# A change to a kernel

A Trainium2 kernel in raw Bass. Each change is traced through the code before it is run; then its result is given, and at the end why.

## The inputs

From the reference program:

~~~python
kernel_name = 'mk_recurrent_d1_jaxref_r8_6560c7'
~~~

The reference program's inputs, by name, type and shape:

~~~text
L0_attn_x: float32 [8, 512, 128]
L0_attn_Wq: float32 [8, 128, 128]
L0_attn_bq: float32 [8, 128]
L0_attn_Wk: float32 [8, 128, 128]
L0_attn_bk: float32 [8, 128]
L0_attn_Wv: float32 [8, 128, 128]
L0_attn_bv: float32 [8, 128]
L0_attn_Wo: float32 [8, 128, 128]
L0_attn_bo: float32 [8, 128]
L0_attn_g1: float32 [8, 128]
L0_attn_be1: float32 [8, 128]
L0_attn_g2: float32 [8, 128]
L0_attn_be2: float32 [8, 128]
L0_attn_W1: float32 [8, 128, 512]
L0_attn_c1: float32 [8, 512]
L0_attn_W2: float32 [8, 512, 128]
L0_attn_c2: float32 [8, 128]
L0_attn_gf: float32 [128]
L0_attn_bef: float32 [128]
L0_ffn_ln_g: float32 [128]
L0_ffn_ln_b: float32 [128]
L0_ffn_bn_g: float32 [128]
L0_ffn_bn_b: float32 [128]
L0_ffn_bn_mean: float32 [128]
L0_ffn_bn_var: float32 [128]
L0_ffn_Wr: float32 [128, 8]
L0_ffn_br: float32 [8]
L0_ffn_W_down: float32 [8, 128, 64]
L0_ffn_b_down: float32 [8, 64]
L0_ffn_W_up: float32 [8, 64, 128]
L0_ffn_b_up: float32 [8, 128]
~~~

## The kernel

This version passes the check below. Parts that the changes do not touch are left out, as marked.

~~~python
import concourse.bass as bass
from concourse import mybir
from contextlib import ExitStack
P = 128
EPS = 1e-5
DEN_EPS = 1e-6
def build(nc, x, Wq, bq, Wk, bk, Wv, bv, Wo, bo, g1, be1, g2, be2, W1, c1, W2, c2, gf, bef,
          ln_g, ln_b, bn_g, bn_b, bn_mean, bn_var, Wr, br, W_down, b_down, W_up, b_up, out):
    F32 = mybir.dt.float32
    F32R = mybir.dt.float32r
    I32 = mybir.dt.int32
    ALU = mybir.AluOpType
    ACT = mybir.ActivationFunctionType
    AX = mybir.AxisListType
    SEQS, S, D = x.shape
    L = Wq.shape[0]
    F = W1.shape[2]
    FC = F // P
    DH = D // 16
    UNITS = L * SEQS
    TT = S // P
# ... lines 22 to 25 left out
    with ExitStack() as ctx:
        def sb(name, shape, dt=F32):
            return ctx.enter_context(nc.sbuf_tensor(name, shape, dt))
# ... lines 29 to 32 left out
        ident = sb("ident", [P, P])
# ... lines 34 to 38 left out
        eps_col = sb("eps_col", [P, 1])
# ... lines 40 to 49 left out
        C_LN_G, C_LN_B, C_BN_G, C_BN_B, C_BN_MEAN, C_BN_VAR, C_GF, C_BEF = range(8)
# ... lines 51 to 54 left out
        z_hi = sb("z_hi", [P, SEQS, S], F32R)
        z_lo = sb("z_lo", [P, SEQS, S], F32R)
# ... lines 57 to 68 left out
        cg2_hi = sb("cg2_hi", [P, D], F32R)
        cg2_lo = sb("cg2_lo", [P, D], F32R)
# ... lines 71 to 86 left out
        c1_f = sb("c1_f", [P, FC])
        colb = sb("colb", [P, FC + 2])
        cb2 = sb("cb2", [P, 1])
# ... lines 90 to 106 left out
        hc2 = sb("hc2", [P, S])
        sq2 = sb("sq2", [P, S])
        sq2_hi = sb("sq2_hi", [P, S], F32R)
        sq2_lo = sb("sq2_lo", [P, S], F32R)
        lnv1 = sb("lnv1", [P, S])
        lnv2 = sb("lnv2", [P, S])
        rstd1 = sb("rstd1", [P, S])
        rstd2 = sb("rstd2", [P, S])
# ... lines 115 to 117 left out
        z2 = sb("z2", [P, S])
        hid = sb("hid", [P, FC, S])
        hid_hi = sb("hid_hi", [P, FC, S], F32R)
        hid_lo = sb("hid_lo", [P, FC, S], F32R)
        kv_ps = [ps(f"kv_ps{i}", [P, TT // 2, 2 * D]) for i in range(2)]
        q_ps = ps("q_ps", [P, S])
        small_ps = ps("small_ps", [P, 512])
        KV_KSUM, KVT, KVO = small_ps[:, 0:P + 1], small_ps[:, 2 * P:3 * P], small_ps[:, 3 * P:4 * P]
        BIAS, COLB = small_ps[:, 0:2 * P], small_ps[:, 2 * P:2 * P + 8]
        att_ps = ps("att_ps", [P, S])
        up_ps = [ps(f"up_ps{i}", [P, S]) for i in range(2)]
        down_ps = ps("down_ps", [P, S])
        names = """const_ready vec_in ffn_vec_in row_in cols_ps cols_ready lv_ready ffn_cols_ps ffn_cols_ready
            bn_stats stats ln_x_s r_x_ready r_x_sq v_xn_ready r_xn_ready r_f_ready
            xn xn_ps xn_hi zf zf_ps zf_fm_s bn_ln bn_rstd bn_chain logit_ps logit softmax_e gate_diag
            gate_ps gate_bc_ready routed expert_in e_down e_hid_s e_up gated
            raw_loaded sp_waited att_fold ffn_fold wqkv_split cg2_split wo_ready w1_split ffnw_split
            attb_ps ffnb_ps attb_ready cb1_ready c1_ready cb2_ready
# ... lines 136 to 142 stand in the diff
        def load_layer(sp, l):
# ... lines 144 to 147 left out
            sp.dma_start(raw_bkv[0:1, 0:D], bk[l:l + 1, :] if isinstance(l, int) else bk[bass.ds(l, 1), :]).then_inc(s["raw_loaded"], 16)
            sp.dma_start(raw_bkv[0:1, D:2 * D], bv[l:l + 1, :] if isinstance(l, int) else bv[bass.ds(l, 1), :]).then_inc(s["raw_loaded"], 16)
# ... lines 150 to 175 left out
        def dve_split_wqkv(dve, l, wait_free):
            dve.wait_ge(s["att_fold"], l * ATT_STEPS + 6)
            if wait_free:
                dve.wait_ge(s["qproj"], l * SEQS)
                dve.wait_ge(s["kvproj"], l * SEQS * 2)
            nc.vector.tensor_copy(wqkv_hi[:, :], fold_att[:, :]).then_inc(s["wqkv_split"], 1)
            dve.wait_ge(s["wqkv_split"], l * 2 + 1)
            nc.vector.tensor_tensor(wqkv_lo[:, :], fold_att[:, :], wqkv_hi[:, :].bitcast(F32),
                                    ALU.subtract).then_inc(s["wqkv_split"], 1)
# ... lines 185 to 214 left out
        def dve_fold_ffn_first(dve, l, wait_free):
# ... lines 216 to 267 left out
        def pe_fold_biases(pe, l, wait_free):
# ... lines 269 to 289 left out
        e_hid = sb("e_hid", [HID + 1, 2, S])
# ... lines 291 to 293 left out
        r_x = sb("r_x", [P, SEQS * TT])
        v_xn = sb("v_xn", [P, SEQS * TT])
        r_xn = sb("r_xn", [P, SEQS * TT])
        r_f = sb("r_f", [P, SEQS * TT])
        xn_tm = hid[:, 2:4, :]
        zf_tm = hid[:, 0:2, :]
        zf_fm = gate_tm[:, :, :, :].rearrange("p b s d -> p b (s d)")
        zf_sum = sb("zf_sum", [P, SEQS])
        bn_v = sb("bn_v", [P, 2])
# ... lines 303 to 308 left out
        CONSTS = 14
# ... lines 310 to 318 stand in the diff
                if b % 2 == 0:
                    dve.wait_ge(x_in[b // 2], 16)
                for t in range(TT):
                    nc.vector.bn_stats(st[:, b * TT + t, :], x_tm[:, b, t, :]).then_inc(s["bn_stats"], 1)
            for i in range(b0 * TT, b1 * TT):
                dve.wait_ge(s["bn_stats"], i + 1)
                nc.vector.bn_aggr(mv[:, i, :], st[:, i, :]).then_inc(s["stats"], 1)
        def dve_stats_of_xn(dve, g):
            i0, i1 = STATS_GROUPS[g][0] * TT, STATS_GROUPS[g][1] * TT
            dve.wait_ge(s["r_x_ready"], g + 1)
            nc.vector.tensor_tensor(v_xn[:, i0:i1], r_x[:, i0:i1], r_x[:, i0:i1], ALU.mult).then_inc(s["r_x_sq"], 1)
            dve.wait_ge(s["r_x_sq"], g + 1)
            nc.vector.tensor_tensor(v_xn[:, i0:i1], v_xn[:, i0:i1], mv[:, i0:i1, 1], ALU.mult).then_inc(s["v_xn_ready"], 1)
        def dve_r_f(dve, g):
            i0, i1 = STATS_GROUPS[g][0] * TT, STATS_GROUPS[g][1] * TT
            dve.wait_ge(s["r_xn_ready"], g + 1)
            nc.vector.tensor_tensor(r_f[:, i0:i1], r_xn[:, i0:i1], r_x[:, i0:i1], ALU.mult).then_inc(s["r_f_ready"], 1)
        def act_rstd_x(act, g):
            i0, i1 = STATS_GROUPS[g][0] * TT, STATS_GROUPS[g][1] * TT
            act.wait_ge(s["stats"], i1)
            nc.scalar.activation(ln_x[:, i0:i1], mv[:, i0:i1, 1], ACT.Ln, bias=eps_col[:, :]).then_inc(s["ln_x_s"], 1)
            act.wait_ge(s["ln_x_s"], 2 * g + 1)
            nc.scalar.activation(r_x[:, i0:i1], ln_x[:, i0:i1], ACT.Exp, scale=-0.5).then_inc(s["r_x_ready"], 1)
            act.wait_ge(s["v_xn_ready"], g + 1)
# ... lines 343 to 348 stand in the diff
            for t in range(TT):
# ... lines 350 to 373 stand in the diff
                i = b * TT + t
                nc.gpsimd.tensor_scalar(zf_tm[:, b % 2, t * D:(t + 1) * D], x_tm[:, b, t, :], mv[:, i, 0:1],
                                        r_f[:, i:i + 1], ALU.subtract, ALU.mult).then_inc(s["zf"], 1)
        def pe_zf_transpose(pe, b):
            pe.wait_ge(s["zf"], TT * (b + 1))
            if b >= 1:
                pe.wait_ge(s["zf_fm_s"], b)
            else:
                pe.wait_ge(s["ffn_cols_ready"], 1)
            for t in range(TT):
                last = nc.tensor.transpose(down_ps[:, t * P:(t + 1) * P], zf_tm[:, b % 2, t * D:(t + 1) * D], ident[:, :])
            last.then_inc(s["zf_ps"], 1)
        def act_zf_fm(act, b):
            act.wait_ge(s["zf_ps"], b + 1)
            nc.scalar.activation(zf_fm[:, b, :], down_ps[:, :], ACT.Identity,
                                 scale=ffn_cols[:, C_LN_G:C_LN_G + 1], bias=ffn_cols[:, C_LN_B:C_LN_B + 1],
                                 accum_out=zf_sum[:, b:b + 1]).then_inc(s["zf_fm_s"], 1)
# ... lines 391 to 464 left out
        def pe_expert_down(pe, b):
            if b == 0:
                pe.wait_ge(s["expert_in"], SEQS * 64)
            if b >= 2:
                pe.wait_ge(s["e_hid_s"], b - 1)
            if b == 1:
                pe.wait_ge(s["cbf_ready"], 1)
            bank = small_ps if b % 2 else q_ps
            nc.tensor.matmul(bank[0:HID, :], ew_down[:, b, :], zf_fm[:, b, :], start=True, stop=True).then_inc(s["e_down"], 1)
        def dve_expert_relu(dve, b):
            dve.wait_ge(s["e_down"], b + 1)
            if b >= 2:
                dve.wait_ge(s["e_up"], b - 1)
            bank = small_ps if b % 2 else q_ps
            nc.vector.tensor_scalar(e_hid[0:HID, b % 2, :], bank[0:HID, :], eb_down[:, b:b + 1], 0.0,
                                    ALU.add, ALU.max).then_inc(s["e_hid_s"], 1)
        def pe_expert_up(pe, b):
            pe.wait_ge(s["e_hid_s"], b + 1)
            if b >= 2:
                pe.wait_ge(s["gated"], b - 1)
            for t in range(TT):
                last = nc.tensor.matmul(kv_ps[b % 2][:, t // 2, (t % 2) * D:(t % 2 + 1) * D],
                                        e_hid[:, b % 2, t * P:(t + 1) * P], ew_up[:, b, :], start=True, stop=True)
            last.then_inc(s["e_up"], 1)
        def act_expert_silu(act, b):
# ... lines 490 to 492 left out
            nc.scalar.activation(gate_tm[:, b, :, :], kv_ps[b % 2][:, :, :], ACT.Silu,
                                 scale=gate_bc[:, b:b + 1]).then_inc(s["gated"], 1)
        def dve_final_fold_1(dve):
            dve.wait_ge(s["cg2_split"], L * 2)
            nc.vector.tensor_scalar(fold_cg2[:, :], centre[:, :], layer_vecs[:, L, V_G2P:V_G2P + 1], None,
                                    ALU.mult).then_inc(s["fin_fold"], 1)
            dve.wait_ge(s["att_done"], UNITS)
            dve.wait_ge(s["fin_fold"], 1)
            nc.vector.tensor_copy(cg2_hi[:, :], fold_cg2[:, :]).then_inc(s["fin_fold"], 1)
            dve.wait_ge(s["fin_fold"], 2)
            nc.vector.tensor_tensor(cg2_lo[:, :], fold_cg2[:, :], cg2_hi[:, :].bitcast(F32),
                                    ALU.subtract).then_inc(s["fin_fold"], 1)
        def pe_final_bias(pe):
            pe.wait_ge(s["kvo_sb"], UNITS)
            nc.tensor.matmul(COLB[:, 0:1], centre[:, :], layer_vecs[:, L, V_BE2P:V_BE2P + 1],
                             start=True, stop=True).then_inc(s["cbf_ps"], 1)
# ... lines 509 to 531 stand in the diff
            if w >= 2:
                pe.wait_ge(s["fin_ln_s"], w - 1)
            nc.tensor.matmul(fin_var_ps[w % 2][:, :], mean_f32[:, :], fin_sq[:, w % 2, :],
                             start=True, stop=True).then_inc(s["fin_var"], 1)
        def act_final_rstd(act, w):
            act.wait_ge(s["fin_var"], w + 1)
            if w >= 1:
# ... lines 539 to 552 stand in the diff
                                    ffn_cols[:, C_BEF:C_BEF + 1], ALU.mult, ALU.add).then_inc(s["fin_y"], 1)
        def pe_final_transpose(pe, w):
            pe.wait_ge(s["fin_y"], w + 1)
            if w >= 2:
                pe.wait_ge(s["fin_gated"], w - 1)
            for t in range(TT):
                last = nc.tensor.transpose(fin_out_ps[w % 2][:, t * P:(t + 1) * P],
                                           fin_zb[:, w % 2, t * P:(t + 1) * P], ident[:, :])
            last.then_inc(s["fin_out_ps"], 1)
        def dve_final_gate(dve, w):
            dve.wait_ge(s["fin_out_ps"], w + 1)
            nc.vector.tensor_tensor(gate_tm[:, w], fin_out_ps[w % 2][:, :].rearrange("p (t d) -> p t d", d=D), gate_tm[:, w],
                                    ALU.mult).then_inc(s["fin_gated"], 1)
# ... lines 566 to 568 left out
        def three_pass(dst, w_hi, w_lo, a_hi, a_lo, start, stop):
            nc.tensor.matmul(dst, w_hi, a_hi, start=start, stop=False)
            nc.tensor.matmul(dst, w_lo, a_hi, start=False, stop=False)
            return nc.tensor.matmul(dst, w_hi, a_lo, start=False, stop=stop)
        def is_unit(u):
            return not isinstance(u, int) or 0 <= u < UNITS
        def after_first(u):
            return not isinstance(u, int) or u > 0
        def p_is_not(p, n):
            return not isinstance(p, int) or p != n
        def is_layer(l):
# ... lines 580 to 586 stand in the diff
                a_hi, a_lo = z_hi[:, b, t * P:(t + 1) * P], z_lo[:, b, t * P:(t + 1) * P]
                dst = kv_ps[half][:, t % 2, :]
                nc.tensor.matmul(dst, a_hi, wqkv_hi[:, D:3 * D], start=True, stop=False)
                nc.tensor.matmul(dst, a_hi, wqkv_lo[:, D:3 * D], start=False, stop=False)
                last = nc.tensor.matmul(dst, a_lo, wqkv_hi[:, D:3 * D], start=False, stop=True)
            last.then_inc(s["kvproj"], 1)
# ... lines 593 to 597 left out
        def pe_kv_ksum(pe, u, half):
# ... lines 599 to 602 left out
            for t in (2 * half, 2 * half + 1):
                last = nc.tensor.matmul(KV_KSUM, k_phi[:, t, :], kv1[:, t, D:2 * D + 1], start=(t == 0), stop=(t == TT - 1))
            if half == 1:
                last.then_inc(s["kv_ps"], 1)
        def pe_kv_transpose(pe, u):
            pe.wait_ge(s["kvblk"], u + 1)
            nc.tensor.transpose(KVT, kv_blk[:, :], ident[:, :]).then_inc(s["kvt_ps"], 1)
        def pe_kvo_den(pe, u):
# ... lines 611 to 613 left out
            if is_unit(u - 1):
# ... lines 615 to 620 stand in the diff
            pe.wait_ge(s["kvo_sb"], u + 1)
            pe.wait_ge(s["qn"], u + 1)
            nc.tensor.matmul(att_ps[:, :], kvo[:, :], q_n[:, :], start=False, stop=True).then_inc(s["att_done"], 1)
        def pe_var2(pe, u):
            if is_unit(u + 1):
                pe.wait_ge(s["gelu"], (u + 2) * FC - 1)
            pe.wait_ge(s["sq2lo_s"], u + 1)
            nc.tensor.matmul(up_ps[0][:, :], mean_mat[:, :], sq2_hi[:, :], start=True, stop=False)
            nc.tensor.matmul(up_ps[0][:, :], mean_mat[:, :], sq2_lo[:, :], start=False, stop=True).then_inc(s["var2"], 1)
# ... lines 630 to 635 left out
        def pe_up(pe, u, b, chunks):
# ... lines 637 to 644 left out
            for j in chunks:
                if j >= 2:
                    pe.wait_ge(s["gelu"], u * FC + j - 1)
                three_pass(up_ps[j % 2][:, :], w1_hi[:, j * P:(j + 1) * P], w1_lo[:, j * P:(j + 1) * P],
                           z1_hi[:, b % 2, :], z1_lo[:, b % 2, :], True, True).then_inc(s["up"], 1)
        def pe_down(pe, u, b):
            if after_first(u):
                pe.wait_ge(s["hc2_s"], u)
            three_pass(down_ps[:, :], cg1_hi[:, :], cg1_lo[:, :], z1_hi[:, b % 2, :], z1_lo[:, b % 2, :], True, False)
            for j in range(FC):
                pe.wait_ge(s["hid_lo_s"], u * FC + j + 1)
# ... lines 656 to 662 stand in the diff
                if b == 2:
                    pe.wait_ge(s["w1_split"], l * 2 + 2)
                pe_up(pe, p - 2, b, (0, 1))
# ... lines 666 to 686 left out
            if att:
# ... lines 688 to 693 stand in the diff
                pe_down(pe, p - 2, b)
            if att:
                if b == 0:
                    pe.wait_ge(s["cg2_split"], l * 2 + 2)
# ... lines 698 to 728 stand in the diff
                    act.wait_ge(s["z1_s"], p - 1)
                nc.scalar.activation(rstd1[:, :], lnv1[:, :], ACT.Exp, scale=-0.5).then_inc(s["rstd1_s"], 1)
            if att:
                act.wait_ge(s["den_ps"], p + 1)
                nc.scalar.activation(den[:, :], up_ps[1][:, :], ACT.Ln, bias=den_eps_col[:, :]).then_inc(s["den_sb"], 1)
# ... lines 734 to 736 left out
                nc.scalar.activation(rden[:, :], den[:, :], ACT.Exp, scale=-1.0).then_inc(s["rden_s"], 1)
            if proj:
                act.wait_ge(s["kmin"], p + 2)
                if after_first(p + 1):
                    act.wait_ge(s["kphi"], p + 1)
                nc.scalar.activation(k_exp[:, :, :], k_min[:, :, :], ACT.Exp, bias=neg1_col[:, :]).then_inc(s["kexp"], 1)
                act.wait_ge(s["qmin"], p + 2)
                if after_first(p + 1):
                    act.wait_ge(s["qphi"], p + 1)
# ... lines 746 to 758 stand in the diff
                    act.wait_ge(s["cb1_ready"], l + 1)
                if after_first(p):
                    act.wait_ge(s["sq1lo_s"], p)
                nc.scalar.activation(sq1[:, :], att_ps[:, :], ACT.Square, bias=cb1[:, :]).then_inc(s["sq1_s"], 1)
        def dve_kv_bias(dve, u):
            if after_first(u):
                dve.wait_ge(s["kv_ps"], u)
# ... lines 766 to 780 left out
        def dve_k_phi(dve, u, between=None):
# ... lines 782 to 795 left out
        def dve_blocks(dve, u):
            dve.wait_ge(s["kv_ps"], u + 1)
            if after_first(u):
                dve.wait_ge(s["den_ps"], u)
# ... lines 800 to 805 stand in the diff
        def dve_kvt(dve, u):
            dve.wait_ge(s["kvt_ps"], u + 1)
            if after_first(u):
                dve.wait_ge(s["kvo_ps"], u)
            nc.vector.tensor_copy(kvT_blk[:, :], KVT).then_inc(s["kvt_sb"], 1)
        def dve_kvo(dve, u):
            dve.wait_ge(s["kvo_ps"], u + 1)
# ... lines 813 to 829 stand in the diff
                    dve.wait_ge(s["var1"], p - 1)
                nc.vector.tensor_copy(sq1_hi[:, :], sq1[:, :]).then_inc(s["sq1hi_s"], 1)
# ... lines 832 to 844 stand in the diff
            if ffn:
                dve_hid_hi(dve, u, (2,))
            if att:
                dve_kvt(dve, p)
            if ffn:
                dve_hid_hi(dve, u, (3,))
# ... lines 851 to 860 stand in the diff
                dve.wait_ge(s["rstd1_s"], p)
                if after_first(p - 1):
                    dve.wait_ge(s["z1lo_s"], p - 1)
# ... lines 864 to 871 stand in the diff
                dve.wait_ge(s["z1_s"], p)
                if is_unit(p - 3):
                    dve.wait_ge(s["down"], p - 2)
                nc.vector.tensor_copy(z1_hi[:, (b - 1) % 2, :], z1[:, :]).then_inc(s["z1hi_s"], 1)
            if att and b == 0 and folded:
# ... lines 877 to 882 stand in the diff
                    dve.wait_ge(s["att_done"], p)
                nc.vector.tensor_tensor(q_n[:, :], q_phi[:, :], rden[:, :], ALU.mult).then_inc(s["qn"], 1)
# ... lines 885 to 887 left out
            elif att:
# ... lines 889 to 892 left out
            if b == SEQS - 3 and fold:
                dve_fold_att_first(dve, l + 1, True)
                dve_fold_ffn_first(dve, l + 1, True)
            if b == SEQS - 2 and fold:
                dve_split_wqkv(dve, l + 1, True)
            if b == SEQS - 1 and fold and att:
# ... lines 899 to 935 stand in the diff
                def load_x(i):
                    sp.dma_start(x_tm[:, 2 * i:2 * i + 2, :, :], x_dram[:, 2 * i:2 * i + 2]).then_inc(x_in[i], 16)
                load_x(0)
                for i, v in enumerate((bq, bo, g1, be1, g2, be2, c2)):
                    sp.dma_start(vec_rows[i * L:(i + 1) * L, :], v).then_inc(s["vec_in"], 16)
# ... lines 941 to 978 left out
            def _(pool):
# ... lines 980 to 996 left out
                nc.gpsimd.tensor_tensor(centre[:, :], ident[:, :], mean_f32[:, :], ALU.subtract).then_inc(c, 1)
# ... lines 998 to 1004 left out
                    pool_period(pool, 0, b)
# ... lines 1006 to 1033 stand in the diff
                        pe_period(pe, l, b)
# ... lines 1035 to 1076 stand in the diff
                        act_period(act, l, b)
# ... lines 1078 to 1090 stand in the diff
                        act_final_rstd(act, k - 1)
            @block.vector
            def _(dve):
                dve_stats(dve, 0)
                dve_stats_of_xn(dve, 0)
                dve_xn(dve, 0)
                dve_r_f(dve, 0)
                dve_cols(dve)
# ... lines 1099 to 1152 stand in the diff
def kernel(**inputs):
    import numpy as np
# ... lines 1155 to 1167 left out
~~~

## The check

Each version is built for the chip and then run in the instruction-level simulator with its race detector on. The run must end, and the outputs must be finite and agree with the reference within bounds. A version can fail by a data race, a semaphore race, a deadlock, NaN or inf, wrong values, a read of memory that it has not written, or a refusal by the build. The simulator fills memory that was never written with NaN and refuses most reads of bytes that still belong to an earlier tile. The race detector takes semaphore waits and drains, with what follows from them, as order. Queue order serves between TensorE's matmuls and transposes, except in the row-tile case below; on another engine it does not order a compute instruction's write after an earlier compute instruction's read, whatever the distance. It also counts as data races, when nothing orders them, two engines on one PSUM bank and 32-partition quadrant, reads included; two matmuls from different row tiles of one tiling mode into one bank and quadrant; and two Pool instructions in which different Q7 cores both read or both write the same 16 partitions, the cores being counted from each operand's start partition. A wait on an engine's compute instruction covers its earlier compute instructions. Most reads of SBUF or PSUM bytes last written under another tensor's name are refused, padding included.

## Change 1, to the kernel above

~~~diff
--- before.py
+++ after.py
@@ -136,7 +136,7 @@
             kvproj qproj kv_biased kmin kexp kexpm1 kphi qmin qexp qexpm1 qphi
             kv_ps ksumblk kvblk kvt_ps kvt_sb kvo_ps kvo_sb den_ps den_sb rden_s qn att_done
             sq1_s sq1hi_s sq1lo_s var1 lnv1_s rstd1_s z1_s z1hi_s z1lo_s
-            up gelu hid_hi_s hid_lo_s down hc2_s sq2_s sq2hi_s sq2lo_s var2 lnv2_s rstd2_s z2_s z2hi_s state
+            up gelu hid_hi_s hid_lo_s down hc2_s sq2_s sq2hi_s sq2lo_s var2 lnv2_s rstd2_s z2_s z2hi_s state x_state
             fin_fold cbf_ps cbf_ready fin_h fin_sq_s fin_var fin_ln_s fin_rstd_s fin_z fin_y fin_out_ps
             fin_gated y_ready out_sent""".split()
         s = {n: sem(n) for n in names}
@@ -310,9 +310,9 @@
         cbf = sb("cbf", [P, 1])
         fin_sq = sb("fin_sq", [P, 2, S])
         fin_ln = sb("fin_ln", [P, S])
-        fin_rstd = sb("fin_rstd", [P, S])
+        fin_rstd = sb("fin_rstd", [P, 2, S])
         fin_zb = sb("fin_zb", [P, 2, S])
-        STATS_GROUPS = ((0, 2), (2, SEQS))
+        STATS_GROUPS = [(i, i + 2) for i in range(0, SEQS, 2)]
         def dve_stats(dve, g):
             b0, b1 = STATS_GROUPS[g]
             for b in range(b0, b1):
@@ -343,6 +343,7 @@
             nc.scalar.activation(ln_x[:, i0:i1], v_xn[:, i0:i1], ACT.Ln, bias=eps_col[:, :]).then_inc(s["ln_x_s"], 1)
             act.wait_ge(s["ln_x_s"], 2 * g + 2)
             nc.scalar.activation(r_xn[:, i0:i1], ln_x[:, i0:i1], ACT.Exp, scale=-0.5).then_inc(s["r_xn_ready"], 1)
+        LATE_XN = range(4, SEQS)
         def dve_xn(dve, b):
             if b >= 2:
                 dve.wait_ge(s["xn_ps"], b - 1)
@@ -350,24 +351,27 @@
                 i = b * TT + t
                 nc.vector.tensor_scalar(xn_tm[:, b % 2, t * D:(t + 1) * D], x_tm[:, b, t, :], mv[:, i, 0:1],
                                         r_x[:, i:i + 1], ALU.subtract, ALU.mult).then_inc(s["xn"], 1)
+        def xn_bank(b):
+            return att_ps if b in LATE_XN else up_ps[0]
         def pe_xn_transpose(pe, b):
             pe.wait_ge(s["xn"], TT * (b + 1))
-            if b >= 1:
-                pe.wait_ge(s["state"], b)
+            if b in LATE_XN:
+                pe.wait_ge(s["z1_s"], b - 3)
+            elif b >= 1:
+                pe.wait_ge(s["x_state"], b)
             for t in range(TT):
-                last = nc.tensor.transpose(up_ps[0][:, t * P:(t + 1) * P], xn_tm[:, b % 2, t * D:(t + 1) * D], ident[:, :])
+                last = nc.tensor.transpose(xn_bank(b)[:, t * P:(t + 1) * P], xn_tm[:, b % 2, t * D:(t + 1) * D], ident[:, :])
             last.then_inc(s["xn_ps"], 1)
         def act_xn_hi(act, b):
             act.wait_ge(s["xn_ps"], b + 1)
-            nc.scalar.activation(z_hi[:, b, :], up_ps[0][:, :], ACT.Identity).then_inc(s["xn_hi"], 1)
+            nc.scalar.activation(z_hi[:, b, :], xn_bank(b)[:, :], ACT.Identity).then_inc(s["xn_hi"], 1)
         def dve_xn_lo(dve, b):
             dve.wait_ge(s["xn_hi"], b + 1)
-            nc.vector.tensor_tensor(z_lo[:, b, :], up_ps[0][:, :], z_hi[:, b, :].bitcast(F32),
-                                    ALU.subtract).then_inc(s["state"], 1)
+            nc.vector.tensor_tensor(z_lo[:, b, :], xn_bank(b)[:, :], z_hi[:, b, :].bitcast(F32),
+                                    ALU.subtract).then_inc(s["x_state"], 1)
         def pool_zf(pool, b):
-            for g in range(2):
-                if b == STATS_GROUPS[g][0]:
-                    pool.wait_ge(s["r_f_ready"], g + 1)
+            if b % 2 == 0:
+                pool.wait_ge(s["r_f_ready"], b // 2 + 1)
             if b >= 2:
                 pool.wait_ge(s["zf_ps"], b - 1)
             for t in range(TT):
@@ -509,23 +513,25 @@
         def dve_final_bias(dve):
             dve.wait_ge(s["cbf_ps"], 1)
             nc.vector.tensor_copy(cbf[:, :], COLB[:, 0:1]).then_inc(s["cbf_ready"], 1)
-        fin_h_ps = kv_ps
+        fin_h_ps = (kv_ps[0][:, :, :].rearrange("p a b -> p (a b)"), kv_ps[1][:, :, :].rearrange("p a b -> p (a b)"), down_ps[:, :])
         fin_var_ps = (q_ps, small_ps)
         fin_out_ps = (att_ps, up_ps[1])
         def pe_final_centre(pe, w):
-            pe.wait_ge(s["state"], UNITS + w + 1)
+            pe.wait_ge(s["state"], UNITS - SEQS + w + 1)
             if w == 0:
                 pe.wait_ge(s["fin_fold"], 3)
                 pe.wait_ge(s["gated"], SEQS)
-            if w >= 2:
-                pe.wait_ge(s["fin_z"], w - 1)
-            three_pass(fin_h_ps[w % 2][:, :, :], cg2_hi[:, :], cg2_lo[:, :], z_hi[:, w, :], z_lo[:, w, :],
+            if w == 2:
+                pe.wait_ge(s["hc2_s"], UNITS)
+            if w >= 3:
+                pe.wait_ge(s["fin_z"], w - 2)
+            three_pass(fin_h_ps[w % 3], cg2_hi[:, :], cg2_lo[:, :], z_hi[:, w, :], z_lo[:, w, :],
                        True, True).then_inc(s["fin_h"], 1)
         def act_final_square(act, w):
             act.wait_ge(s["fin_h"], w + 1)
             if w >= 2:
                 act.wait_ge(s["fin_var"], w - 1)
-            nc.scalar.activation(fin_sq[:, w % 2, :], fin_h_ps[w % 2][:, :, :], ACT.Square,
+            nc.scalar.activation(fin_sq[:, w % 2, :], fin_h_ps[w % 3], ACT.Square,
                                  bias=cbf[:, :]).then_inc(s["fin_sq_s"], 1)
         def pe_final_var(pe, w):
             pe.wait_ge(s["fin_sq_s"], w + 1)
@@ -539,14 +545,14 @@
                 act.wait_ge(s["fin_rstd_s"], w)
             nc.scalar.activation(fin_ln[:, :], fin_var_ps[w % 2][:, :], ACT.Ln, bias=eps_col[:, :]).then_inc(s["fin_ln_s"], 1)
             act.wait_ge(s["fin_ln_s"], w + 1)
-            if w >= 1:
-                act.wait_ge(s["fin_z"], w)
-            nc.scalar.activation(fin_rstd[:, :], fin_ln[:, :], ACT.Exp, scale=-0.5).then_inc(s["fin_rstd_s"], 1)
+            if w >= 2:
+                act.wait_ge(s["fin_z"], w - 1)
+            nc.scalar.activation(fin_rstd[:, w % 2, :], fin_ln[:, :], ACT.Exp, scale=-0.5).then_inc(s["fin_rstd_s"], 1)
         def dve_final_z(dve, w):
             dve.wait_ge(s["fin_rstd_s"], w + 1)
             if w >= 2:
                 dve.wait_ge(s["fin_out_ps"], w - 1)
-            nc.vector.scalar_tensor_tensor(fin_zb[:, w % 2, :], fin_h_ps[w % 2][:, :, :].rearrange("p a b -> p (a b)"), cbf[:, :], fin_rstd[:, :],
+            nc.vector.scalar_tensor_tensor(fin_zb[:, w % 2, :], fin_h_ps[w % 3], cbf[:, :], fin_rstd[:, w % 2, :],
                                            ALU.add, ALU.mult).then_inc(s["fin_z"], 1)
             dve.wait_ge(s["fin_z"], w + 1)
             nc.vector.tensor_scalar(fin_zb[:, w % 2, :], fin_zb[:, w % 2, :], ffn_cols[:, C_GF:C_GF + 1],
@@ -580,7 +586,10 @@
             return not isinstance(l, int) or l < L
         def pe_kv(pe, u, b, half):
             if half == 0:
-                pe.wait_ge(s["state"], u + 1)
+                if isinstance(u, int) and u < SEQS:
+                    pe.wait_ge(s["x_state"], u + 1)
+                else:
+                    pe.wait_ge(s["state"], u - SEQS + 1)
                 if after_first(u):
                     pe.wait_ge(s["kv_biased"], u * 2)
             for t in (2 * half, 2 * half + 1):
@@ -615,6 +624,8 @@
                 pe.wait_ge(s["lnv1_s"], u)
             nc.tensor.matmul(up_ps[1][:, :], ksum_blk[:, :], q_phi[:, :], start=True, stop=True).then_inc(s["den_ps"], 1)
         def pe_att(pe, u, b):
+            if isinstance(u, int) and u + 3 in LATE_XN:
+                pe.wait_ge(s["x_state"], u + 4)
             if after_first(u):
                 pe.wait_ge(s["z1_s"], u)
             three_pass(att_ps[:, :], cg2_hi[:, :], cg2_lo[:, :], z_hi[:, b, :], z_lo[:, b, :], True, False)
@@ -656,7 +667,7 @@
                 last = three_pass(down_ps[:, :], w2_hi[:, j, :], w2_lo[:, j, :], hid_hi[:, j, :], hid_lo[:, j, :],
                                   False, j == FC - 1)
             last.then_inc(s["down"], 1)
-        def pe_period(pe, l, b):
+        def pe_period(pe, l, b, between=None):
             p = l * SEQS + b
             att, ffn, ln1, ln2, proj = is_unit(p), is_unit(p - 2), is_unit(p - 1), is_unit(p - 3), is_unit(p + 1)
             if ffn:
@@ -688,6 +699,8 @@
                 if b == 0:
                     pe.wait_ge(s["wo_ready"], l + 1)
                 pe_kvo_den(pe, p)
+            if between:
+                between()
             if ffn:
                 if b == 2:
                     pe.wait_ge(s["ffnw_split"], l * 4 + 4)
@@ -698,31 +711,42 @@
                 pe_att(pe, p, b)
             if b == SEQS - 2 and is_layer(l + 1):
                 pe_fold_biases(pe, l + 1, True)
-        def act_period(act, l, b):
+        def act_gelu(act, u, chunks):
+            for j in chunks:
+                act.wait_ge(s["up"], u * FC + j + 1)
+                if after_first(u):
+                    act.wait_ge(s["hid_lo_s"], (u - 1) * FC + j + 1)
+                nc.scalar.activation(hid[:, j, :], up_ps[j % 2][:, :], ACT.Gelu,
+                                     bias=c1_f[:, j:j + 1]).then_inc(s["gelu"], 1)
+        def act_ln_var2(act, v):
+            act.wait_ge(s["var2"], v + 1)
+            nc.scalar.activation(lnv2[:, :], up_ps[0][:, :], ACT.Ln, bias=eps_col[:, :]).then_inc(s["lnv2_s"], 1)
+        def act_rstd2(act, v):
+            act.wait_ge(s["lnv2_s"], v + 1)
+            if after_first(v):
+                act.wait_ge(s["z2_s"], v)
+            nc.scalar.activation(rstd2[:, :], lnv2[:, :], ACT.Exp, scale=-0.5).then_inc(s["rstd2_s"], 1)
+        def act_hc2(act, u):
+            act.wait_ge(s["down"], u + 1)
+            if after_first(u):
+                act.wait_ge(s["z2_s"], u)
+            nc.scalar.activation(hc2[:, :], down_ps[:, :], ACT.Identity, bias=cb2[:, :]).then_inc(s["hc2_s"], 1)
+        def act_period(act, l, b, between=None):
             p = l * SEQS + b
             att, ffn, ln1, ln2, proj = is_unit(p), is_unit(p - 2), is_unit(p - 1), is_unit(p - 3), is_unit(p + 1)
             u, v = p - 2, p - 3
             if ffn:
                 if b == 2:
                     act.wait_ge(s["c1_ready"], l + 1)
-                for j in range(FC):
-                    act.wait_ge(s["up"], u * FC + j + 1)
-                    if after_first(u):
-                        act.wait_ge(s["hid_lo_s"], (u - 1) * FC + j + 1)
-                    nc.scalar.activation(hid[:, j, :], up_ps[j % 2][:, :], ACT.Gelu,
-                                         bias=c1_f[:, j:j + 1]).then_inc(s["gelu"], 1)
+                act_gelu(act, u, range(FC))
                 nc.scalar.preload_act_table_set("natural_log_exp_and_others")
             if ln2:
-                act.wait_ge(s["var2"], v + 1)
-                nc.scalar.activation(lnv2[:, :], up_ps[0][:, :], ACT.Ln, bias=eps_col[:, :]).then_inc(s["lnv2_s"], 1)
+                act_ln_var2(act, v)
             if ln1:
                 act.wait_ge(s["var1"], p)
                 nc.scalar.activation(lnv1[:, :], up_ps[1][:, :], ACT.Ln, bias=eps_col[:, :]).then_inc(s["lnv1_s"], 1)
             if ln2:
-                act.wait_ge(s["lnv2_s"], v + 1)
-                if after_first(v):
-                    act.wait_ge(s["z2_s"], v)
-                nc.scalar.activation(rstd2[:, :], lnv2[:, :], ACT.Exp, scale=-0.5).then_inc(s["rstd2_s"], 1)
+                act_rstd2(act, v)
             if ln1:
                 act.wait_ge(s["lnv1_s"], p)
                 if after_first(p - 1):
@@ -746,13 +770,12 @@
                 nc.scalar.activation(q_exp[:, :], q_min[:, :], ACT.Exp).then_inc(s["qexp"], 1)
             if att and is_unit(p - 1) and p_is_not(p, 1):
                 nc.scalar.preload_act_table_set("gelu_and_others")
+            if between:
+                between()
             if ffn:
-                act.wait_ge(s["down"], u + 1)
                 if b == 2:
                     act.wait_ge(s["cb2_ready"], l + 1)
-                if after_first(u):
-                    act.wait_ge(s["z2_s"], u)
-                nc.scalar.activation(hc2[:, :], down_ps[:, :], ACT.Identity, bias=cb2[:, :]).then_inc(s["hc2_s"], 1)
+                act_hc2(act, u)
             if att:
                 act.wait_ge(s["att_done"], p + 1)
                 if b == 0:
@@ -800,6 +823,8 @@
             nc.vector.tensor_scalar(ksum_blk[:, :], head_mask[:, :], KV_KSUM[:, D:D + 1], None, ALU.mult).then_inc(s["ksumblk"], 1)
             nc.vector.tensor_tensor(kv_blk[:, :], KV_KSUM[:, 0:D], head_mask[:, :], ALU.mult).then_inc(s["kvblk"], 1)
         def dve_hid_hi(dve, u, chunks):
+            if after_first(u):
+                dve.wait_ge(s["down"], u)
             for j in chunks:
                 dve.wait_ge(s["gelu"], u * FC + j + 1)
                 nc.vector.tensor_copy(hid_hi[:, j, :], hid[:, j, :]).then_inc(s["hid_hi_s"], 1)
@@ -813,17 +838,27 @@
             if after_first(u):
                 dve.wait_ge(s["att_done"], u)
             nc.vector.tensor_copy(kvo[:, :], KVO).then_inc(s["kvo_sb"], 1)
-        def dve_period(dve, l, b):
+        def dve_sq2_hi(dve, v):
+            dve.wait_ge(s["sq2_s"], v + 1)
+            if after_first(v):
+                dve.wait_ge(s["var2"], v)
+            nc.vector.tensor_copy(sq2_hi[:, :], sq2[:, :]).then_inc(s["sq2hi_s"], 1)
+        def dve_z2(dve, v):
+            dve.wait_ge(s["rstd2_s"], v + 1)
+            if after_first(v):
+                dve.wait_ge(s["state"], v)
+            nc.vector.tensor_tensor(z2[:, :], hc2[:, :], rstd2[:, :], ALU.mult).then_inc(s["z2_s"], 1)
+        def dve_z2_hi(dve, v, b):
+            dve.wait_ge(s["z2_s"], v + 1)
+            nc.vector.tensor_copy(z_hi[:, b, :], z2[:, :]).then_inc(s["z2hi_s"], 1)
+        def dve_period(dve, l, b, early=None, between=None):
             p = l * SEQS + b
             att, ffn, ln1, ln2, proj = is_unit(p), is_unit(p - 2), is_unit(p - 1), is_unit(p - 3), is_unit(p + 1)
             u, v = p - 2, p - 3
             fold = is_layer(l + 1)
             folded = not isinstance(l, int) or 0 < l < L
             if ln2:
-                dve.wait_ge(s["sq2_s"], v + 1)
-                if after_first(v):
-                    dve.wait_ge(s["var2"], v)
-                nc.vector.tensor_copy(sq2_hi[:, :], sq2[:, :]).then_inc(s["sq2hi_s"], 1)
+                dve_sq2_hi(dve, v)
             if ln1:
                 dve.wait_ge(s["sq1_s"], p)
                 if after_first(p - 1):
@@ -832,13 +867,13 @@
                 dve.wait_ge(s["sq1hi_s"], p)
                 nc.vector.tensor_tensor(sq1_lo[:, :], sq1[:, :], sq1_hi[:, :].bitcast(F32),
                                         ALU.subtract).then_inc(s["sq1lo_s"], 1)
+            if early:
+                early()
             if b == 0 and folded:
                 dve_split_cg2(dve, l, True)
             if b == 2 and folded:
                 dve_split_ffn(dve, l, True)
             if ffn:
-                if after_first(u):
-                    dve.wait_ge(s["down"], u)
                 dve_hid_hi(dve, u, (0, 1))
             if att:
                 dve_blocks(dve, p)
@@ -851,10 +886,7 @@
             if proj:
                 dve_kv_bias(dve, p + 1)
             if ln2:
-                dve.wait_ge(s["rstd2_s"], v + 1)
-                if after_first(v):
-                    dve.wait_ge(s["state"], v + SEQS)
-                nc.vector.tensor_tensor(z2[:, :], hc2[:, :], rstd2[:, :], ALU.mult).then_inc(s["z2_s"], 1)
+                dve_z2(dve, v)
             if proj:
                 dve_k_min(dve, p + 1)
             if ln1:
@@ -864,8 +896,7 @@
                 nc.vector.scalar_tensor_tensor(z1[:, :], att_ps[:, :], cb1[:, :], rstd1[:, :],
                                                ALU.add, ALU.mult).then_inc(s["z1_s"], 1)
             if ln2:
-                dve.wait_ge(s["z2_s"], v + 1)
-                nc.vector.tensor_copy(z_hi[:, (b - 3) % SEQS, :], z2[:, :]).then_inc(s["z2hi_s"], 1)
+                dve_z2_hi(dve, v, (b - 3) % SEQS)
             if proj:
                 dve_q_min(dve, p + 1)
             if ln1:
@@ -877,6 +908,8 @@
                 nc.vector.tensor_copy(cb1[:, :], colb[:, 0:1]).then_inc(s["cb1_ready"], 1)
             if b == 2 and folded:
                 dve_fold_cb2(dve, l, True)
+            if between:
+                between()
             if att:
                 dve.wait_ge(s["rden_s"], p + 1)
                 if after_first(p):
@@ -899,37 +932,45 @@
                 dve_fold_wo(dve, l + 1, True)
             if b == SEQS - 2 and fold:
                 dve_fold_att_biases(dve, l + 1, True)
+        def pool_sq2_lo(pool, v):
+            pool.wait_ge(s["sq2hi_s"], v + 1)
+            if after_first(v):
+                pool.wait_ge(s["var2"], v)
+            nc.gpsimd.tensor_tensor(sq2_lo[:, :], sq2[:, :], sq2_hi[:, :].bitcast(F32),
+                                    ALU.subtract).then_inc(s["sq2lo_s"], 1)
+        def pool_hid_lo(pool, u):
+            if after_first(u):
+                pool.wait_ge(s["down"], u)
+            for j in range(FC):
+                pool.wait_ge(s["hid_hi_s"], u * FC + j + 1)
+                nc.gpsimd.tensor_tensor(hid_lo[:, j, :], hid[:, j, :], hid_hi[:, j, :].bitcast(F32),
+                                        ALU.subtract).then_inc(s["hid_lo_s"], 1)
+        def pool_z2_lo(pool, v, b):
+            pool.wait_ge(s["z2hi_s"], v + 1)
+            nc.gpsimd.tensor_tensor(z_lo[:, b, :], z2[:, :], z_hi[:, b, :].bitcast(F32),
+                                    ALU.subtract).then_inc(s["state"], 1)
+        def pool_sq2(pool, u):
+            pool.wait_ge(s["hc2_s"], u + 1)
+            if after_first(u):
+                pool.wait_ge(s["sq2lo_s"], u)
+            nc.gpsimd.tensor_tensor(sq2[:, :], hc2[:, :], hc2[:, :], ALU.mult).then_inc(s["sq2_s"], 1)
         def pool_period(pool, l, b):
             p = l * SEQS + b
             ffn, ln1, ln2 = is_unit(p - 2), is_unit(p - 1), is_unit(p - 3)
             u, v = p - 2, p - 3
             if ln2:
-                pool.wait_ge(s["sq2hi_s"], v + 1)
-                if after_first(v):
-                    pool.wait_ge(s["var2"], v)
-                nc.gpsimd.tensor_tensor(sq2_lo[:, :], sq2[:, :], sq2_hi[:, :].bitcast(F32),
-                                        ALU.subtract).then_inc(s["sq2lo_s"], 1)
+                pool_sq2_lo(pool, v)
             if ffn:
-                if after_first(u):
-                    pool.wait_ge(s["down"], u)
-                for j in range(FC):
-                    pool.wait_ge(s["hid_hi_s"], u * FC + j + 1)
-                    nc.gpsimd.tensor_tensor(hid_lo[:, j, :], hid[:, j, :], hid_hi[:, j, :].bitcast(F32),
-                                            ALU.subtract).then_inc(s["hid_lo_s"], 1)
+                pool_hid_lo(pool, u)
             if ln1:
                 pool.wait_ge(s["z1hi_s"], p)
                 nc.gpsimd.tensor_tensor(z1_lo[:, (b - 1) % 2, :], z1[:, :], z1_hi[:, (b - 1) % 2, :].bitcast(F32),
                                         ALU.subtract).then_inc(s["z1lo_s"], 1)
             if ln2:
-                pool.wait_ge(s["z2hi_s"], v + 1)
-                nc.gpsimd.tensor_tensor(z_lo[:, (b - 3) % SEQS, :], z2[:, :], z_hi[:, (b - 3) % SEQS, :].bitcast(F32),
-                                        ALU.subtract).then_inc(s["state"], 1)
+                pool_z2_lo(pool, v, (b - 3) % SEQS)
             if ffn:
-                pool.wait_ge(s["hc2_s"], u + 1)
-                if after_first(u):
-                    pool.wait_ge(s["sq2lo_s"], u)
-                nc.gpsimd.tensor_tensor(sq2[:, :], hc2[:, :], hc2[:, :], ALU.mult).then_inc(s["sq2_s"], 1)
-        LAST_STEP_BEFORE = 3
+                pool_sq2(pool, u)
+        LAST_STEP_BEFORE = 2
         with nc.Block() as block:
             @block.sync
             def _(sp):
@@ -1006,28 +1047,37 @@
                 with pool.Fori(1, L - 1) as l:
                     for b in range(SEQS):
                         pool_period(pool, l, b)
-                for b in range(SEQS + 3):
+                for b in range(SEQS + 1):
                     pool_period(pool, L - 1 + b // SEQS, b % SEQS)
+                pool_hid_lo(pool, UNITS - 1)
+                pool_sq2_lo(pool, UNITS - 2)
+                pool_z2_lo(pool, UNITS - 2, SEQS - 2)
+                pool_sq2(pool, UNITS - 1)
+                pool_sq2_lo(pool, UNITS - 1)
+                pool_z2_lo(pool, UNITS - 1, SEQS - 1)
                 for w in range(SEQS):
                     pool_final_residual(pool, w)
             @block.tensor
             def _(pe):
                 pe_cols(pe)
                 pe_xn_transpose(pe, 0)
+                pe_fold_biases(pe, 0, False)
                 pe_period(pe, -1, SEQS - 1)
-                pe_fold_biases(pe, 0, False)
                 pe_xn_transpose(pe, 1)
                 pe_period(pe, 0, 0)
                 pe_ffn_cols(pe)
-                for b in range(2, SEQS):
-                    pe_zf_transpose(pe, b - 2)
-                    pe_xn_transpose(pe, b)
-                pe_zf_transpose(pe, SEQS - 2)
-                pe_zf_transpose(pe, SEQS - 1)
-                pe_period(pe, 0, 1)
+                pe_xn_transpose(pe, 2)
+                pe_xn_transpose(pe, 3)
+                for b in range(4):
+                    pe_zf_transpose(pe, b)
+                pe_period(pe, 0, 1, lambda: pe_xn_transpose(pe, 4))
+                for b in range(4, SEQS):
+                    pe_zf_transpose(pe, b)
                 pe_logits(pe)
                 pe_gate_bc(pe)
-                for b in range(2, SEQS):
+                for b in range(2, 5):
+                    pe_period(pe, 0, b, lambda: pe_xn_transpose(pe, b + 3))
+                for b in range(5, SEQS):
                     pe_period(pe, 0, b)
                 with pe.Fori(1, L - 1) as l:
                     for b in range(SEQS):
@@ -1035,42 +1085,55 @@
                 for b in range(SEQS):
                     pe_period(pe, L - 1, b)
                 pe_period(pe, L, 0)
+                last = UNITS - 1
                 pe_final_bias(pe)
                 pe_expert_down(pe, 0)
-                for b in range(1, SEQS):
-                    pe_expert_down(pe, b)
-                    pe_expert_up(pe, b - 1)
-                pe_expert_up(pe, SEQS - 1)
-                pe_period(pe, L, 1)
-                for k in range(SEQS + 2):
+                pe_expert_down(pe, 1)
+                pe_expert_up(pe, 0)
+                pe_up(pe, last, 1, range(FC))
+                pe_expert_down(pe, 2)
+                pe_expert_up(pe, 1)
+                pe_expert_down(pe, 3)
+                pe_down(pe, last, 1)
+                for b in range(2, SEQS):
+                    pe_expert_up(pe, b)
+                    if b + 2 < SEQS:
+                        pe_expert_down(pe, b + 2)
+                pe_var2(pe, last - 1)
+                for k in range(SEQS + 3):
                     if k == LAST_STEP_BEFORE:
-                        pe_period(pe, L, 2)
+                        pe_var2(pe, last)
                     if k < SEQS:
                         pe_final_centre(pe, k)
                     if 0 <= k - 1 < SEQS:
                         pe_final_var(pe, k - 1)
-                    if k >= 2:
-                        pe_final_transpose(pe, k - 2)
+                    if k >= 3:
+                        pe_final_transpose(pe, k - 3)
             @block.scalar
             def _(act):
                 nc.scalar.preload_act_table_set("natural_log_exp_and_others")
                 act.wait_ge(s["const_ready"], CONSTS)
                 act_rstd_x(act, 0)
                 act_xn_hi(act, 0)
+                act_rstd_x(act, 1)
                 act_period(act, -1, SEQS - 1)
                 act_xn_hi(act, 1)
                 act_period(act, 0, 0)
+                act_rstd_x(act, 2)
+                act_rstd_x(act, 3)
                 act_bn_rstd(act)
-                act_rstd_x(act, 1)
-                for b in range(2, SEQS):
-                    act_zf_fm(act, b - 2)
-                    act_xn_hi(act, b)
-                act_zf_fm(act, SEQS - 2)
-                act_zf_fm(act, SEQS - 1)
-                act_period(act, 0, 1)
+                act_xn_hi(act, 2)
+                act_xn_hi(act, 3)
+                for b in range(4):
+                    act_zf_fm(act, b)
+                act_period(act, 0, 1, lambda: act_xn_hi(act, 4))
+                for b in range(4, SEQS):
+                    act_zf_fm(act, b)
                 act_softmax(act)
                 nc.scalar.preload_act_table_set("gelu_and_others")
-                for b in range(2, SEQS):
+                for b in range(2, 5):
+                    act_period(act, 0, b, lambda: act_xn_hi(act, b + 3))
+                for b in range(5, SEQS):
                     act_period(act, 0, b)
                 with act.Fori(1, L - 1) as l:
                     for b in range(SEQS):
@@ -1078,13 +1141,19 @@
                 for b in range(SEQS):
                     act_period(act, L - 1, b)
                 act_period(act, L, 0)
+                last = UNITS - 1
+                nc.scalar.preload_act_table_set("gelu_and_others")
+                act_gelu(act, last, range(FC))
                 for b in range(SEQS):
                     act_expert_silu(act, b)
-                nc.scalar.preload_act_table_set("gelu_and_others")
-                act_period(act, L, 1)
+                nc.scalar.preload_act_table_set("natural_log_exp_and_others")
+                act_ln_var2(act, last - 1)
+                act_rstd2(act, last - 1)
+                act_hc2(act, last)
                 for k in range(SEQS + 1):
                     if k == LAST_STEP_BEFORE:
-                        act_period(act, L, 2)
+                        act_ln_var2(act, last)
+                        act_rstd2(act, last)
                     if k < SEQS:
                         act_final_square(act, k)
                     if k >= 1:
@@ -1099,54 +1168,69 @@
                 dve_xn(dve, 1)
                 dve.wait_ge(s["const_ready"], CONSTS)
                 dve_fold_att_first(dve, 0, False)
+                dve_fold_ffn_first(dve, 0, False)
+                dve_split_wqkv(dve, 0, False)
                 dve_xn_lo(dve, 0)
-                dve_split_wqkv(dve, 0, False)
-                dve_fold_ffn_first(dve, 0, False)
+                dve_stats(dve, 1)
+                dve_stats_of_xn(dve, 1)
                 dve_fold_att_biases(dve, 0, False)
+                dve_r_f(dve, 1)
                 dve.wait_ge(s["attb_ready"], 5)
                 dve_period(dve, -1, SEQS - 1)
                 dve_xn_lo(dve, 1)
                 dve_fold_wo(dve, 0, False)
                 dve_split_cg2(dve, 0, False)
                 nc.vector.tensor_copy(cb1[:, :], colb[:, 0:1]).then_inc(s["cb1_ready"], 1)
-                dve_period(dve, 0, 0)
+                dve_period(dve, 0, 0, None, lambda: dve_stats(dve, 2))
+                dve_stats_of_xn(dve, 2)
+                dve_xn(dve, 2)
+                dve_r_f(dve, 2)
                 dve.wait_ge(s["ffn_cols_ps"], 1)
                 nc.vector.tensor_copy(ffn_cols[:, :], down_ps[:, 0:8]).then_inc(s["ffn_cols_ready"], 1)
-                dve_stats(dve, 1)
-                dve_stats_of_xn(dve, 1)
-                dve_xn(dve, 2)
-                dve_r_f(dve, 1)
-                for b in range(3, SEQS):
-                    dve_xn(dve, b)
-                    dve_xn_lo(dve, b - 1)
-                dve_xn_lo(dve, SEQS - 1)
-                dve_period(dve, 0, 1)
+                dve_xn(dve, 3)
+                dve_stats(dve, 3)
+                dve_stats_of_xn(dve, 3)
+                dve_xn_lo(dve, 2)
+                dve_r_f(dve, 3)
+                dve_xn_lo(dve, 3)
+                dve_period(dve, 0, 1, lambda: dve_xn(dve, 4))
+                dve_xn_lo(dve, 4)
                 dve_batch_norm(dve)
                 dve_route(dve)
                 dve_split_w1(dve, 0, False)
                 dve_split_ffn(dve, 0, False)
                 dve_fold_c1(dve, 0, False)
                 dve_fold_cb2(dve, 0, False)
-                for b in range(2, SEQS):
+                for b in range(2, 5):
+                    dve_period(dve, 0, b, lambda: dve_xn(dve, b + 3))
+                    dve_xn_lo(dve, b + 3)
+                for b in range(5, SEQS):
                     dve_period(dve, 0, b)
                 with dve.Fori(1, L - 1) as l:
                     for b in range(SEQS):
                         dve_period(dve, l, b)
                 for b in range(SEQS):
                     dve_period(dve, L - 1, b)
-                dve_final_fold_1(dve)
-                dve_period(dve, L, 0)
+                dve_period(dve, L, 0, lambda: dve_final_fold_1(dve))
+                last = UNITS - 1
                 dve_final_bias(dve)
-                for b in range(SEQS):
+                dve_expert_relu(dve, 0)
+                dve_expert_relu(dve, 1)
+                dve_hid_hi(dve, last, range(FC))
+                dve_sq2_hi(dve, last - 1)
+                for b in range(2, SEQS):
                     dve_expert_relu(dve, b)
-                dve_period(dve, L, 1)
-                for k in range(SEQS + 2):
+                dve_z2(dve, last - 1)
+                dve_z2_hi(dve, last - 1, SEQS - 2)
+                for k in range(1, SEQS + 3):
                     if k == LAST_STEP_BEFORE:
-                        dve_period(dve, L, 2)
-                    if 0 <= k - 1 < SEQS:
-                        dve_final_z(dve, k - 1)
-                    if k >= 2:
-                        dve_final_gate(dve, k - 2)
+                        dve_sq2_hi(dve, last)
+                        dve_z2(dve, last)
+                        dve_z2_hi(dve, last, SEQS - 1)
+                    if 0 <= k - 2 < SEQS:
+                        dve_final_z(dve, k - 2)
+                    if k >= 3:
+                        dve_final_gate(dve, k - 3)
 NAMES = ("x", "Wq", "bq", "Wk", "bk", "Wv", "bv", "Wo", "bo", "g1", "be1", "g2", "be2", "W1", "c1", "W2", "c2",
          "gf", "bef")
 FFN_NAMES = ("ln_g", "ln_b", "bn_g", "bn_b", "bn_mean", "bn_var", "Wr", "br", "W_down", "b_down", "W_up", "b_up")
~~~

### Trace

1. The diff in order:
- `names`: new semaphore `x_state`.
- `fin_rstd`: gains two slots. `STATS_GROUPS`: pairs of sequences.
- `LATE_XN = range(4, SEQS)` and `xn_bank`: late transposes use `att_ps`, early ones `up_ps[0]`; `dve_xn_lo` now increments `x_state`.
- `pool_zf`: waits `r_f_ready` at every even b.
- Final phase: `fin_h_ps` becomes three banks (`kv_ps[0]`, `kv_ps[1]`, `down_ps`), with shifted `fin_z` waits and `state` counts less SEQS.
- `pe_kv`: `x_state` or `state`. `pe_att`: waits `x_state` for u+3 in `LATE_XN`.
- `pe_period`, `act_period`, `dve_period`: hooks `between` and `early`; helpers are split out. The `down` wait moves into `dve_hid_hi`.
- Pool tail and `LAST_STEP_BEFORE = 2`.
- Engine programs: xn of sequences 4 to 7 moves into periods 1 to 4 of layer 0; the tail of the last two units is spread among the expert steps.

2. Sizes. `x_tm[:, 2 * i:2 * i + 2]` loads pairs. An [P, S] fp32 PSUM tile with TT = S // P and chunks `(0, 1)`, `(2,)`, `(3,)` suggests S = 512, D = 128, FC = 4. b + 3 for b in 2..4 plus the bn pairing gives SEQS = 8. `fin_rstd` grows by one S-wide row, 2 KiB; no total can be formed from the printed lines.

3. Statistics. Group g covers i0 = 8g to 8g+8. `act.wait_ge(s["stats"], i1)` wants 8, 16, 24, 32, and ACT runs g = 0, 1, 2, 3. `ln_x_s` reaches 2g+1 and 2g+2 in the same order. DVE runs `dve_stats(1)`, `dve_stats_of_xn(1)`, then `dve_r_f(1)`, while ACT has `act_rstd_x(act, 1)` after `act_xn_hi(act, 0)`. The latter needs only xn of sequence 0, so the chain moves. The `load_x` calls past 0 are left out.

4. Moved `pe_fold_biases(pe, 0, False)` now precedes period -1. DVE has `dve_fold_att_first`, `dve_fold_ffn_first` and `dve_split_wqkv` before anything that needs PE after `pe_cols`. The body of the PE fold is left out, but its likely producers come early, and `dve_fold_att_biases` comes before `dve_period(dve, -1, ...)`, which fits the new PE order.

5. Does the `up_ps[0]` handover for b = 1, 2, 3 hold? PE waits `x_state` 1, 2, 3, each raised by `dve_xn_lo` of the previous b, whose own wait on `xn_hi` covers the ACT read. Both readers are done. Closed by `elif b >= 1: pe.wait_ge(s["x_state"], b)`.

6. The `att_ps` handover in period 1. `pe_xn_transpose(pe, 4)` waits xn 20 and z1_s 1. z1 of unit 0 reads `att_ps` and follows `rstd1_s`, which comes after the ACT Square of unit 0. Then `pe_att` with u = 1 waits `x_state` 5, raised by `dve_xn_lo(dve, 4)` after DVE's period 1. The printed part of that DVE period needs nothing from `pe_att` of unit 1. Pool may stand in `pool_zf` for sequence 6, waiting `zf_ps` 5, which PE raises after period 1. Period 1 has no FFN and PE needs no `z1lo_s` there. No cycle shows.

7. The lambdas use `b` late, but each is called inside the same trip, so b + 3 is 5, 6, 7 as meant.

8. Where does the normalised x live while it waits? `dve_xn` writes `xn_tm[:, b % 2, ...]`, and the kept line reads `xn_tm = hid[:, 2:4, :]`. So sequence 5 goes to `hid[:, 3]`, sequence 6 to `hid[:, 2]` and sequence 7 to `hid[:, 3]`. Before the change every xn was finished before period 2, the first with an FFN. Now `dve_period(dve, 0, b, lambda: dve_xn(dve, b + 3))` issues xn of 5 in period 2.

9. Period 2 by hand: p = 2, ffn true, u = 0. ACT runs `act_gelu(act, 0, range(FC))`, which writes `hid[:, j, :]` for j = 0..3. For j = 3 it waits `up` 4, and `after_first(0)` is false, so there is no `hid_lo_s` wait. What gates `up` 4? `gelu` 2, the z1 operands of unit 0 from period 1, and `w1_split` 2, which DVE raised in `dve_split_w1`, before the period. The printed part of the chain nowhere waits on `xn` 24.

10. In the other direction, does DVE's xn of 5 wait for the GELU? Its only wait is `dve.wait_ge(s["xn_ps"], b - 1)`, with value 4. The DVE steps ahead of it in the period are the `sq1` splits, which depend on unit 1's Square from period 1. So DVE's four writes to `hid[:, 3]` and ACT's write of the same 2 KiB per partition are ordered by nothing shown.

11. Could an unseen line in the middle of `pe_period` put `up` 4 after the transpose, so that PE orders them? The transpose of 5 waits `z1_s` 2. z1 of unit 1 waits `rstd1_s` 2, which ACT issues after all four GELUs in period 2. If `up` 4 came after the transpose, ACT would never reach `rstd1`, a deadlock. So the transpose must follow the GELU of chunk 3. The xn data thus has to survive a GELU written to the same bytes, which it cannot when DVE is first. When ACT is first, xn destroys the GELU output before `dve_hid_hi(dve, u, (3,))` copies it, since `early()` stands ahead of all `dve_hid_hi` calls on that queue.

12. The same holds for period 3: xn of 6 writes `hid[:, 2]` while Pool's `pool_hid_lo` for unit 0 may still read it and ACT's GELU of unit 1 writes it. Period 4 repeats this with `hid[:, 3]`.

13. Remaining places, briefly. `fin_h_ps` slot 2 is `down_ps`, guarded by `hc2_s` UNITS at w = 2. The reuse at w = 3 waits `fin_z` 1; `fin_z` rises twice per w only if the second op counted, and that op increments `fin_y`. `fin_rstd` slot w % 2 waits `fin_z` w - 1, which is its previous reader. `state` for the final centre of w is UNITS - 8 + w + 1, the count after z2_lo of that unit.

14. Weighing: the handovers of PSUM banks and the new counts close. The aliasing of `xn_tm` onto `hid[:, 2:4]` does not. It arises on every schedule in layer 0, period 2, before the tail is reached. Values would be wrong too, but the race detector should meet the unordered DVE and ACT writes first.

Verdict before the run: it fails with a data race (chance of passing: 4 in 100).

### Result

The version failed with a data race.

~~~text
RaceCondition: Single-core race (core 0)
WRITE(hid) without proper synchronization with prior op WRITE(hid) which is DVE instruction #198, but this WRITE is only synchronized with DVE instructions through #194.
Prior Instruction I-5106 : DVE TensorScalarPtr wait:S[xn_ps]>=4 out=[dt.float32@hid_set+1536:[[2048, 128], [1, 128]]] in=[dt.float32@x_tm_set+2560:[[4096, 128], [1, 128]], dt.float32@mv_set+40:[[64, 128], [1, 1]], dt.float32@r_x_set+20:[[32, 128], [1, 1]]] op0=AluOpType.subtract reverse0=False op1=AluOpType.mult reverse1=False apply_transpose=False is_tensor_scalar_addr=False is_scalar_tensor_tensor=False is_tensor_tensor_scan=False negate_second_output=False  update:S[xn]++1
Current Instruction I-3606 : ACT Activation wait:S[up]>=4 out=[dt.float32@hid_set+1536:[[2048, 128], [1, 512]]] in=[dt.float32@up_ps1_set:[[512, 128], [1, 512]], dt.float32@c1_f_set+3:[[4, 128], [1, 1]], 1, 0] func=ActivationFunctionType.Gelu  update:S[gelu]++1
~~~

## Trying a fix

Steps 8 to 10 found it: DVE #198, `xn_ps>=4`, writes sequence 5 at `hid+1536`; ACT's GELU, `up>=4`, overwrites it, ordered only through #194. Periods 3 and 4 repeat the slip. Both values must survive, so `xn_tm` needs other bytes; `fin_zb` is visibly used only in the final phase.

~~~diff
--- before.py
+++ after.py
@@ -296,5 +296,6 @@
         r_xn = sb("r_xn", [P, SEQS * TT])
         r_f = sb("r_f", [P, SEQS * TT])
-        xn_tm = hid[:, 2:4, :]
+        fin_zb = sb("fin_zb", [P, 2, S])
+        xn_tm = fin_zb[:, :, :]
         zf_tm = hid[:, 0:2, :]
         zf_fm = gate_tm[:, :, :, :].rearrange("p b s d -> p b (s d)")
@@ -312,5 +313,4 @@
         fin_ln = sb("fin_ln", [P, S])
         fin_rstd = sb("fin_rstd", [P, 2, S])
-        fin_zb = sb("fin_zb", [P, 2, S])
         STATS_GROUPS = [(i, i + 2) for i in range(0, SEQS, 2)]
         def dve_stats(dve, g):
~~~

Late xn writes no longer touch `hid`, and slot reuse keeps its `xn_ps` wait. `dve_final_z` follows DVE's wait on `xn_hi` 8, hence every transpose. The SBUF total is unchanged. `zf_tm` stays in `hid[:, 0:2]`, but ACT passes all `zf_ps` waits before period 2. What remains is a left-out use of `fin_zb`, or a second race or deadlock in the reordered periods or the tail. Chance of passing: 80 in 100.

The patched version passed the check.

The pass confirms that, in the simulator, the patched version has no race on `hid` and that no second fault was hidden; it was not run on a chip. The patch cures the fault and gives up none of the change: xn keeps its late place and no wait was added. One definition moves every xn, so sequences 6 and 7 are mended too. That no left-out line uses `fin_zb` in these periods was a guess, which the pass supports.

## Why change 1 failed

The rule is that bytes shared by two views need an order between their writers, and that each value must outlive its last read. The Trainium skill's architecture page gives the ground: engines synchronise only through semaphores. Before the change every `dve_xn` preceded `dve_split_w1`, whose `w1_split` PE awaits before the first `pe_up`. With the transpose of sequence 5 behind `z1_s` 2 and `early()` ahead of `dve_hid_hi` on DVE's queue, no order of the two writes saves both values, so a chip would be harmed (not run).

The trace in hindsight. The forecast was right. Step 8 found the alias, and steps 9 to 11 followed it to the pair in the message.

Step 12 is false in "Pool's `pool_hid_lo` for unit 0 may still read it". In period 3 `dve_sq2_hi` waits for `sq2_s` 1 before `early()`. That needs `hc2_s` 1, then `down` 1, and `pe_down` waits for `hid_lo_s` up to 4. Those Pool reads are therefore finished, and in period 4 the same chain, one unit later, finishes those of unit 1. Its other half, xn of 6 against the GELU of unit 1 on `hid[:, 2]`, likely stands (not run). In the patched version xn shares no bytes with `hid`.

Step 4 rests on left-out fold bodies. The patched version's pass settles the doubts of steps 4, 6 and 13 for the simulator.

To carry over. When a software-pipelining change moves a producer into a later period, resolve every alias of its scratch buffer and list who writes the underlying bytes between the new write and its last read, and who must still read what the new write overwrites. Here a view of `hid` outlived the phase in which `hid` was free.
